# A change to a kernel

A Trainium2 kernel in Tile. Each change is traced through the code before it is run; then its result is given, and at the end why.

## The inputs

From the reference program:

~~~python
kernel_name = 'mk_conv_attn_hybrid_d4_conv_nhwc96_6cbbf9'
~~~

The reference program's inputs, by name, type and shape:

~~~text
x: float32 [4, 64, 64, 96]
L0_conv_W_in: float32 [384, 96]
L0_conv_conv_w: float32 [192, 192, 3, 3]
L0_conv_conv_b: float32 [192]
L0_conv_x_proj_w: float32 [38, 192]
L0_conv_dt_proj_w: float32 [192, 6]
L0_conv_dt_proj_b: float32 [192]
L0_conv_A_logs: float32 [192, 16]
L0_conv_Ds: float32 [192]
L0_conv_W_out: float32 [96, 192]
L1_conv_dw_kernel: float32 [3, 3, 1, 96]
L1_conv_dw_bias: float32 [96]
L1_conv_pw_kernel: float32 [1, 1, 96, 96]
L1_conv_pw_bias: float32 [96]
L1_conv_gamma: float32 [96]
L1_conv_beta: float32 [96]
L1_conv_moving_mean: float32 [96]
L1_conv_moving_var: float32 [96]
L2_attn_Wqkv: float32 [96, 288]
L2_attn_bqkv: float32 [288]
L2_attn_Wff: float32 [96, 96]
L2_attn_bff: float32 [96]
L2_ffn_W1: float32 [384, 96]
L2_ffn_b1: float32 [384]
L2_ffn_W2: float32 [96, 384]
L2_ffn_b2: float32 [96]
L3_attn_w1: float32 [192, 96]
L3_attn_bn1_gamma: float32 [192]
L3_attn_bn1_beta: float32 [192]
L3_attn_bn1_mean: float32 [192]
L3_attn_bn1_var: float32 [192]
L3_attn_r: float32 [192, 192]
L3_attn_i: float32 [192, 192]
L3_attn_rb: float32 [192]
L3_attn_ib: float32 [192]
L3_attn_w2: float32 [96, 192]
L3_attn_bn2_gamma: float32 [96]
L3_attn_bn2_beta: float32 [96]
L3_attn_bn2_mean: float32 [96]
L3_attn_bn2_var: float32 [96]
L3_ffn_W1: float32 [384, 96]
L3_ffn_b1: float32 [384]
L3_ffn_W2: float32 [96, 384]
L3_ffn_b2: float32 [96]
~~~

## The kernel

This version passes the check below.

~~~python
from contextlib import ExitStack
import numpy as np
import concourse.bass as bass
import concourse.tile as tile
from concourse import mybir
from concourse._compat import with_exitstack
F32 = mybir.dt.float32
F16 = mybir.dt.float16
F8 = mybir.dt.float8e5
AF = mybir.ActivationFunctionType
ALU = mybir.AluOpType
PSUM = bass.MemoryType.PSUM
DRAM = bass.MemoryType.DRAM
NB = 4
HW = 64
L = HW * HW
C = 96
DI = 192
NS = 16
NG = DI // 8
RK = 6
BLK = 512
NBLK = L // BLK
RPB = BLK // HW
HID = 384
N1 = 64
def conv_taps():
    return [(1, 1)] + [(y, x) for y in range(3) for x in range(3) if (y, x) != (1, 1)]
def tap_window(ky, kx, r0):
    dy, dx = ky - 1, kx - 1
    ra, rb = max(0, -dy - r0), min(RPB, HW - dy - r0)
    ca, cb = max(0, -dx), min(HW, HW - dx)
    return dy, dx, ra, rb, ca, cb
CH = 1024
NCH = L // CH
@with_exitstack
def layer0(ctx: ExitStack, tc: tile.TileContext, a: dict, x1):
    nc = tc.nc
    cp = ctx.enter_context(tc.tile_pool(name="a_const", bufs=1))
    big = ctx.enter_context(tc.tile_pool(name="a_big", bufs=1))
    wk = ctx.enter_context(tc.tile_pool(name="a_work", bufs=1))
    dr = ctx.enter_context(tc.tile_pool(name="a_dram", bufs=1, space=DRAM))
    ps = ctx.enter_context(tc.tile_pool(name="a_psum", bufs=1, space=PSUM))
    def const(name, shape, src):
        t = cp.tile(shape, F32, tag=name, name=name)
        nc.sync.dma_start(t, src)
        return t
    gavg = const("gavg", [C, C], a["gavg"])
    w_in = const("w_in", [C, 2 * DI], a["w_inT"])
    conv_w = const("conv_w", [C, 2, 9, DI], a["convT"])
    conv_b = const("conv_b", [C, 2], a["conv_b"])
    xproj = const("xproj", [C, 2, RK + 2 * NS], a["xprojT"])
    dt_w = const("dt_w", [RK, DI], a["dt_wT"])
    dt_b = const("dt_b", [C, 2], a["dt_b"])
    w_out = const("w_out", [C, 2, C], a["w_outT"])
    red = const("red", [128, 32], a["red"])
    d4 = const("d4", [C, 2], a["ds"])
    nega = const("nega", [128, NG], a["a_logs"])
    nc.vector.tensor_scalar(d4, d4, 4.0, None, ALU.mult)
    nc.scalar.activation(nega, nega, AF.Exp)
    one = cp.tile([C, 2], F32, tag="one", name="one")
    nc.vector.memset(one[:, 0:1], 1.0)
    nc.vector.memset(one[:, 1:2], -1.0)
    nc.vector.tensor_scalar(nega, nega, -1.0, None, ALU.mult)
    def dram(name, shape):
        return [dr.tile(shape, F32, tag=f"{name}{b}", name=f"{name}{b}") for b in range(NB)]
    delta_s = [dram("delta_s", [DI, L]), dram("deltaT_s", [DI, L])]
    du_s = [dram("du_s", [DI, L]), dram("duT_s", [DI, L])]
    bc_s = [dram("bc_s", [2 * NS, L]), dram("bcT_s", [2 * NS, L])]
    y_s = [dram("y_s", [DI, L]), dram("yT_s", [DI, L])]
    y2_s = dram("y2_s", [DI, L])
    ud_s = dram("ud_s", [DI, L])
    sz_s = dram("sz_s", [DI, L])
    def k2(name, shape=(C, BLK)):
        return wk.tile(list(shape), F32, tag="k2", name=name, bufs=11)
    def k10(name):
        return wk.tile([C, RPB + 2, HW], F32, tag="k10", name=name, bufs=2)
    def pre_psum(name, rows=C, cols=BLK):
        t = ps.tile([128, BLK], F32, tag="pre", name=name, bufs=3)
        return t[:rows, :cols]
    ordered = [False]
    def natural_exp():
        ins = nc.scalar.preload_act_table_set("natural_log_exp_and_others")
        if not ordered[0]:
            tc.keep_in_program_order(ins)
    def turn(src, dst):
        n = src.shape[0]
        yield "short"
        t = wk.tile([C, L], F32, tag="turn", name="turn")
        nc.sync.dma_start(t[:n, :], src)
        for q in range(NCH):
            yield "short"
            o = wk.tile([C, CH], F32, tag="turned", name="turned", bufs=2)
            w = CH // HW
            nc.scalar.copy(
                o[:n, :].rearrange("p (w h) -> p w h", h=HW),
                t[:n, :].rearrange("p (h w) -> p w h", w=HW)[:, q * w : (q + 1) * w, :],
            )
            nc.scalar.dma_start(dst[:, q * CH : (q + 1) * CH], o[:n, :])
    def pre(b):
        x = a["xT"][:, b * L : (b + 1) * L]
        stats = wk.tile([C, NBLK, 6], F32, tag="stats", name="stats")
        for i in range(0, NBLK, 2):
            yield "short"
            for k in (i, i + 1):
                xs = k2("xs")
                nc.sync.dma_start(xs, x[:, k * BLK : (k + 1) * BLK])
                nc.vector.bn_stats(stats[:, k, :], xs)
        yield "short"
        mv = wk.tile([C, 2], F32, tag="mv", name="mv")
        nc.vector.bn_aggr(mv, stats.rearrange("p a b -> p (a b)"))
        gn = wk.tile([C, 4], F32, tag="gn", name="gn", bufs=2)
        pm = pre_psum("pm", C, 1)
        nc.tensor.matmul(pm, lhsT=gavg, rhs=mv[:, 0:1], start=True, stop=True)
        yield "short"
        nc.vector.tensor_copy(gn[:, 2:3], pm)
        nc.vector.tensor_tensor(gn[:, 3:4], mv[:, 0:1], gn[:, 2:3], ALU.subtract)
        nc.vector.tensor_tensor(gn[:, 3:4], gn[:, 3:4], gn[:, 3:4], ALU.mult)
        nc.vector.tensor_tensor(gn[:, 3:4], gn[:, 3:4], mv[:, 1:2], ALU.add)
        pv = pre_psum("pv", C, 1)
        nc.tensor.matmul(pv, lhsT=gavg, rhs=gn[:, 3:4], start=True, stop=True)
        yield "short"
        nc.vector.tensor_scalar(gn[:, 3:4], pv, 1e-5, None, ALU.add)
        yield "long"
        nc.scalar.activation(gn[:, 3:4], gn[:, 3:4], AF.Sqrt)
        natural_exp()
        yield "short"
        nc.vector.reciprocal(gn[:, 0:1], gn[:, 3:4])
        nc.vector.tensor_tensor(gn[:, 1:2], gn[:, 2:3], gn[:, 0:1], ALU.mult)
        nc.vector.tensor_scalar(gn[:, 1:2], gn[:, 1:2], -1.0, None, ALU.mult)
        def rows_of(i):
            r0 = RPB * i
            return r0, max(r0 - 1, 0), min(r0 + RPB + 1, HW)
        def load_x(i):
            _, lo, hi = rows_of(i)
            xb = k10("xb")
            nc.sync.dma_start(
                xb[:, : hi - lo, :], x[:, lo * HW : hi * HW].rearrange("p (r w) -> p r w", w=HW)
            )
            return xb
        nxt = load_x(0)
        late = []
        for i in range(NBLK):
            r0, lo, hi = rows_of(i)
            n = hi - lo
            cols = slice(i * BLK, (i + 1) * BLK)
            def store(dst, src):
                late.append((dst, src))
            def flush():
                for dst, src in late:
                    nc.sync.dma_start(dst, src)
                late.clear()
            yield "short"
            flush()
            xb = nxt
            nc.scalar.activation(
                xb[:, :n, :], xb[:, :n, :], AF.Identity, scale=gn[:, 0:1], bias=gn[:, 1:2]
            )
            if i + 1 < NBLK:
                nxt = load_x(i + 1)
            xp = wk.tile([C, 2, RPB + 2, HW], F32, tag="xp", name="xp")
            parts = ((0, 5), (5, n))
            def project(c):
                ps_ = []
                for ra, rb in parts:
                    p = pre_psum("p_xp", C, (rb - ra) * HW)
                    nc.tensor.matmul(
                        p, lhsT=w_in[:, c * C : (c + 1) * C], rhs=xb[:, ra:rb, :],
                        start=True, stop=True,
                    )
                    ps_.append(p)
                return ps_
            def projected(c, ps_):
                for (ra, rb), p in zip(parts, ps_):
                    nc.scalar.copy(xp[:, c, ra:rb, :], p.rearrange("p (r w) -> p r w", w=HW))
            p0 = project(0)
            yield "short"
            projected(0, p0)
            p1 = project(1)
            yield "short"
            projected(1, p1)
            u = wk.tile([C, 2, BLK], F32, tag="u", name="u", bufs=2)
            def conv(oc):
                p = pre_psum("p_conv")
                pr = p.rearrange("p (r w) -> p r w", w=HW)
                todo = [(t, kc) for t in conv_taps() for kc in range(2)]
                for k, ((ky, kx), kc) in enumerate(todo):
                    dy, dx, ra, rb, ca, cb = tap_window(ky, kx, r0)
                    at = r0 + dy - lo
                    nc.tensor.matmul(
                        pr[:, ra:rb, ca:cb],
                        lhsT=conv_w[:, kc, ky * 3 + kx, oc * C : (oc + 1) * C],
                        rhs=xp[:, kc, at + ra : at + rb, ca + dx : cb + dx],
                        start=(k == 0), stop=(k == len(todo) - 1),
                    )
                return p
            def gate(c):
                p = pre_psum("p_z")
                nc.tensor.matmul(
                    p, lhsT=w_in[:, DI + c * C : DI + (c + 1) * C],
                    rhs=xb[:, r0 - lo : r0 - lo + RPB, :], start=True, stop=True,
                )
                return p
            pc = [conv(0)]
            yield "short"
            pc.append(conv(1))
            yield "short"
            pz = [gate(0)]
            yield "long"
            nc.scalar.activation(u[:, 0, :], pc[0], AF.Silu, bias=conv_b[:, 0:1])
            pz.append(gate(1))
            nc.scalar.activation(u[:, 1, :], pc[1], AF.Silu, bias=conv_b[:, 1:2])
            for c in range(2):
                sz = k2("sz")
                nc.scalar.activation(sz, pz[c], AF.Silu)
                nc.scalar.dma_start(sz_s[b][c * C : (c + 1) * C, cols], sz)
            natural_exp()
            yield "short"
            for c in range(2):
                ud = k2("ud")
                nc.scalar.mul(ud, u[:, c, :], d4[:, c : c + 1])
                nc.scalar.dma_start(ud_s[b][c * C : (c + 1) * C, cols], ud)
            px = pre_psum("p_xd", RK + 2 * NS)
            for c in range(2):
                nc.tensor.matmul(
                    px, lhsT=xproj[:, c, :], rhs=u[:, c, :], start=(c == 0), stop=(c == 1)
                )
            yield "short"
            xd = k2("xd", (RK + 2 * NS, BLK))
            nc.scalar.copy(xd, px)
            nc.scalar.dma_start(bc_s[0][b][:, cols], xd[RK : RK + 2 * NS, :])
            def step(c):
                p = pre_psum("p_dt")
                nc.tensor.matmul(
                    p, lhsT=dt_w[:, c * C : (c + 1) * C], rhs=xd[:RK, :], start=True, stop=True
                )
                return p
            def exponentials(c, p):
                e, r = k2("e"), k2("r")
                nc.scalar.activation(e, p, AF.Abs, bias=dt_b[:, c : c + 1])
                nc.scalar.activation(r, p, AF.Relu, bias=dt_b[:, c : c + 1])
                nc.scalar.activation(e, e, AF.Exp, scale=-1.0)
                return e, r
            def logarithms(e):
                w, lg = k2("w"), k2("lg")
                nc.scalar.activation(w, e, AF.Identity, bias=one[:, 0:1])
                nc.scalar.activation(lg, w, AF.Ln)
                nc.scalar.activation(w, w, AF.Identity, bias=one[:, 1:2])
                return w, lg
            def sums(c, e, r, w, lg):
                rows = slice(c * C, (c + 1) * C)
                nc.gpsimd.tensor_tensor(w, w, e, ALU.subtract)
                nc.gpsimd.tensor_tensor(r, r, lg, ALU.add)
                yield "short"
                nc.gpsimd.tensor_tensor(r, r, w, ALU.subtract)
                store(delta_s[0][b][rows, cols], r)
                du = k2("du")
                nc.gpsimd.tensor_tensor(du, r, u[:, c, :], ALU.mult)
                store(du_s[0][b][rows, cols], du)
            pd = step(0)
            yield "short"
            e0, r0_ = exponentials(0, pd)
            pd = step(1)
            yield "short"
            w0, lg0 = logarithms(e0)
            yield "short"
            e1, r1 = exponentials(1, pd)
            for k in sums(0, e0, r0_, w0, lg0):
                yield k
                flush()
                w1, lg1 = logarithms(e1)
            yield "short"
            flush()
            for k in sums(1, e1, r1, w1, lg1):
                yield k
        yield "short"
        flush()
    def turns(b):
        yield from turn(bc_s[0][b], bc_s[1][b])
        for c in range(2):
            rows = slice(c * C, (c + 1) * C)
            yield from turn(delta_s[0][b][rows, :], delta_s[1][b][rows, :])
            yield from turn(du_s[0][b][rows, :], du_s[1][b][rows, :])
    def turn_back(b):
        for c in range(2):
            rows = slice(c * C, (c + 1) * C)
            yield from turn(y_s[1][b][rows, :], y2_s[b][rows, :])
    def post(b):
        def load(i, c):
            rows, cols = slice(c * C, (c + 1) * C), slice(i * BLK, (i + 1) * BLK)
            ts = []
            for name, src in (("y_in", y_s[0]), ("u_in", ud_s), ("y2_in", y2_s), ("sz_in", sz_s)):
                t = k2(name)
                nc.sync.dma_start(t, src[b][rows, cols])
                ts.append(t)
            return ts
        yield "short"
        held = load(0, 0)
        for i in range(NBLK):
            cols = slice(i * BLK, (i + 1) * BLK)
            p = pre_psum("p_out")
            for c in range(2):
                yield "short"
                y, u, y2, sz = held
                if (i, c) != (NBLK - 1, 1):
                    held = load(i + c, 1 - c)
                nc.gpsimd.tensor_tensor(y, y, u, ALU.add)
                nc.gpsimd.tensor_tensor(y, y, y2, ALU.add)
                yield "short"
                nc.gpsimd.tensor_tensor(y, y, sz, ALU.mult)
                nc.tensor.matmul(p, lhsT=w_out[:, c, :], rhs=y, start=(c == 0), stop=(c == 1))
            xr = k2("xr")
            nc.sync.dma_start(xr, a["xT"][:, b * L + i * BLK : b * L + (i + 1) * BLK])
            yield "short"
            nc.vector.tensor_tensor(xr, p, xr, ALU.add)
            nc.scalar.activation(xr, xr, AF.Relu)
            nc.scalar.dma_start(x1[b][:, cols], xr)
    def chunk(q):
        return slice(q * CH, (q + 1) * CH)
    halves = [(b, o) for b in range(NB) for o in ((0, 1) if b < NB - 1 else (1, 0))]
    phases = [(b, g, o) for b, o in halves for g in range(NG)]
    N = len(phases)
    dls, Bs, Ss, reps, pys = {}, {}, {}, {}, {}
    def load_delta(n, q):
        if n < N:
            b, g, o = phases[n]
            t = dls[n, q] = big.tile([128, CH], F32, tag="dl", name="dl", bufs=6)
            nc.sync.dma_start(
                t, delta_s[o][b][g * 8 : g * 8 + 8, chunk(q)].unsqueeze(0).broadcast_to([NS, 8, CH])
            )
    def load_du(n, q):
        if n < N:
            b, g, o = phases[n]
            t = Bs[n, q] = big.tile([128, CH], F32, tag="B", name="B", bufs=8)
            nc.sync.dma_start(
                t, du_s[o][b][g * 8 : g * 8 + 8, chunk(q)].unsqueeze(0).broadcast_to([NS, 8, CH])
            )
    def load_rep(h, k, q):
        if h < len(halves):
            b, o = halves[h]
            t = reps[h, k, q] = big.tile([128, CH], F32, tag=f"rep{k}", name=f"rep{k}", bufs=NCH)
            nc.sync.dma_start(
                t,
                bc_s[o][b][k * NS : (k + 1) * NS, chunk(q)].unsqueeze(1).broadcast_to([NS, 8, CH]),
            )
    def times_b(n, q):
        if n < N:
            nc.gpsimd.tensor_tensor(Bs[n, q], Bs[n, q], reps[n // NG, 0, q], ALU.mult)
    def times_c(n, q):
        if n >= 0:
            nc.gpsimd.tensor_tensor(Ss[n, q], Ss[n, q], reps[n // NG, 1, q], ALU.mult)
    def decay(n, q):
        if n < N:
            pa = ps.tile([128, CH], F32, tag="pa", name="pa", bufs=2)
            g = phases[n][1]
            nc.scalar.activation(pa, dls[n, q], AF.Exp, scale=nega[:, g : g + 1])
            return pa
    def reduce(n, q):
        if n < 0:
            return
        if q % 2 == 1:
            pys[n, q // 2] = ps.tile([128, BLK], F32, tag="py", name="py")
        py = pys[n, q // 2]
        for k in range(2):
            at = 32 * (2 * (q % 2) + k)
            nc.tensor.matmul(
                py[at : at + 32, :], lhsT=red, rhs=Ss[n, q][:, k * BLK : (k + 1) * BLK],
                start=True, stop=True,
            )
    def result(n, half):
        if n < 0:
            return
        b, g, o = phases[n]
        ys = wk.tile([128, BLK], F32, tag="ys", name="ys", bufs=2)
        nc.scalar.copy(ys, pys.pop((n, half)))
        for j in range(4):
            i = 4 * half + j
            nc.scalar.dma_start(
                y_s[o][b][g * 8 : g * 8 + 8, i * BLK : (i + 1) * BLK], ys[32 * j : 32 * j + 8, :]
            )
    aside = []
    first = []
    def piece(long=True):
        while aside:
            if not first:
                first.append(next(aside[0], None))
            if first[0] == "long" and not long:
                return False
            if first.pop() is not None:
                first.append(next(aside[0], None))
                return True
            aside.pop(0)
        return False
    def surroundings(h):
        b, o = halves[h]
        if h % 2 == 0:
            if h == 0:
                yield from turns(0)
            if b > 0:
                yield from turn_back(b - 1)
                yield from post(b - 1)
            if b + 1 < NB:
                yield from pre(b + 1)
                yield from turns(b + 1)
        elif b + 1 == NB:
            yield from turn_back(b)
    for _ in pre(0):
        pass
    for q in range(NCH):
        load_rep(0, 0, q)
        load_du(0, q)
        load_delta(0, q)
        times_b(0, q)
    for q in range(NCH):
        load_rep(0, 1, q)
        load_du(1, q)
    with tc.manual_schedule():
        ordered[0] = True
        pa = decay(0, 0)
        last = {}
        for n in range(N + 1):
            h = n // NG
            end = n == N
            for q in range(NCH):
                if q == 0:
                    load_du(n + 1, 3) if n > 0 else None
                if q < 2:
                    load_delta(n + 1, q)
                if n % NG == 0 and n > 0 and q > 0:
                    load_rep(h, 1, q - 1)
                later = decay(n, q + 1) if q < 3 else decay(n, 2)
                if q == 0:
                    times_c(n - 1, 0)
                times_b(n + 1, q)
                if q == 0:
                    result(n - 1, 1)
                if q < 2:
                    reduce(n - 1, 1 - q)
                if q == 2:
                    result(n - 1, 0)
                if end:
                    continue
                s = Ss[n, q] = big.tile([128, CH], F32, tag="S", name="S", bufs=6)
                nc.vector.tensor_tensor_scan(
                    s, pa, Bs[n, q], Ss[n, q - 1][:, CH - 1 : CH] if q else 0.0, ALU.mult, ALU.add
                )
                if q < 3:
                    pa = later
                last[0] = later
            if end:
                break
            if n % NG == 0 and n > 0:
                load_rep(h, 1, 3)
            if n % NG == 1:
                aside.append(surroundings(h))
            for k, q in enumerate(reversed(range(NCH))):
                if k < 2:
                    load_delta(n + 1, 2 + k)
                if k > 0:
                    load_du(n + 2, k - 1)
                if n % NG == NG - 2:
                    load_rep(h + 1, 0, k)
                if k == 1:
                    pa, later = later, decay(n, 1)
                elif k == 2:
                    pa, later = later, decay(n, 0)
                elif k == 3:
                    pa, later = later, decay(n + 1, 0)
                R = Bs[n, q]
                nc.vector.tensor_tensor_scan(
                    R[:, ::-1], pa[:, ::-1], R[:, ::-1],
                    Bs[n, q + 1][:, 0:1] if k else 0.0, ALU.mult, ALU.add,
                )
                nc.vector.tensor_tensor(Ss[n, q], Ss[n, q], R, ALU.add)
                if k > 0:
                    times_c(n, q + 1)
                if k > 1:
                    reduce(n, q + 2)
                for _ in range(2 if k == 0 else 1):
                    piece(long=k == 0)
            pa = later
        while piece():
            pass
    ordered[0] = False
    for _ in post(NB - 1):
        pass
@with_exitstack
def layers123(ctx: ExitStack, tc: tile.TileContext, a: dict, x1, out):
    nc = tc.nc
    cp = ctx.enter_context(tc.tile_pool(name="b_const", bufs=1))
    big = ctx.enter_context(tc.tile_pool(name="b_big", bufs=2))
    setup = ExitStack()
    tmp = setup.enter_context(tc.tile_pool(name="b_setup", bufs=4))
    ps = ctx.enter_context(tc.tile_pool(name="b_psum", bufs=6, space=PSUM))
    def psum(name, rows=128, cols=BLK, tag="mm", bufs=6):
        return ps.tile([128, BLK], F32, tag=tag, name=name, bufs=bufs)[:rows, :cols]
    turn = [0]
    def evacuate(dst, src, relu=False):
        turn[0] ^= 1
        if turn[0]:
            nc.scalar.activation(dst, src, AF.Relu if relu else AF.Copy)
        elif relu:
            nc.vector.tensor_scalar(dst, src, 0.0, None, ALU.max)
        else:
            nc.vector.tensor_copy(dst, src)
    def const(name, shape, src):
        t = cp.tile(shape, F32, tag=name, name=name)
        nc.sync.dma_start(t, src)
        return t
    def scratch(name, shape):
        return tmp.tile(shape, F32, tag="w_tmp", name=name)
    ident = const("ident", [128, 128], a["ident"])
    mean_w = const("mean_w", [C, C], a["mean_w"])
    head_mask = const("head_mask", [C, C], a["head_mask"])
    dft1 = const("dft1", [128, 2, N1], a["dft1"])
    idft1 = const("idft1", [128, 2, N1], a["idft1"])
    def rsqrt(t, eps):
        nc.vector.tensor_scalar(t, t, eps, None, ALU.add)
        nc.scalar.activation(t, t, AF.Sqrt)
        nc.vector.reciprocal(t, t)
    pw = const("pw", [C, C], a["pw"])
    dw = const("dw", [C, 9], a["dw"])
    l1v = const("l1v", [C, 6], a["l1v"])
    taps = cp.tile([C, 9, C], F32, tag="taps", name="taps")
    for t in range(9):
        nc.vector.tensor_scalar(taps[:, t, :], pw, dw[:, t : t + 1], None, ALU.mult)
    l1s = cp.tile([C, 2], F32, tag="l1s", name="l1s")
    nc.vector.tensor_copy(l1s[:, 0:1], l1v[:, 5:6])
    rsqrt(l1s[:, 0:1], 1e-3)
    nc.vector.tensor_tensor(l1s[:, 0:1], l1s[:, 0:1], l1v[:, 2:3], ALU.mult)
    p = psum("p_dwb", C, 1)
    nc.tensor.matmul(p, lhsT=pw, rhs=l1v[:, 0:1], start=True, stop=True)
    nc.vector.tensor_tensor(l1s[:, 1:2], p, l1v[:, 1:2], ALU.add)
    nc.vector.tensor_tensor(l1s[:, 1:2], l1s[:, 1:2], l1v[:, 4:5], ALU.subtract)
    nc.vector.tensor_tensor(l1s[:, 1:2], l1s[:, 1:2], l1s[:, 0:1], ALU.mult)
    nc.vector.tensor_tensor(l1s[:, 1:2], l1s[:, 1:2], l1v[:, 3:4], ALU.add)
    wk_a = const("wk_a", [C + 1, C], a["wk_a"])
    wv_a = const("wv_a", [C + 1, C], a["wv_a"])
    wqT = const("wqT", [C, C], a["wqT"])
    bq = const("bq", [C, 1], a["bq"])
    wff = const("wff", [C, C], a["wff"])
    bff = const("bff", [C, 1], a["bff"])
    def quantised(name, shape, src):
        t = scratch(name + "_f", shape)
        nc.sync.dma_start(t, src)
        q = cp.tile(shape, F8, tag=name, name=name)
        nc.vector.tensor_copy(q, t, saturate=False)
        return q
    def ffn_weights(n):
        w1 = quantised(f"w1_{n}", [C, HID], a[f"{n}_W1T"])
        w2 = quantised(f"w2_{n}", [128, 3, C], a[f"{n}_W2T"])
        biases = []
        for k, shape in (("b1", [128, 3]), ("b2", [C, 1])):
            q = quantised(f"{k}q_{n}", shape, a[f"{n}_{k}"])
            t = cp.tile(shape, F32, tag=f"{k}_{n}", name=f"{k}_{n}")
            nc.vector.tensor_copy(t, q)
            biases.append(t)
        return w1, w2, *biases
    ffn2 = ffn_weights("L2")
    ffn3 = ffn_weights("L3")
    w1s = cp.tile([C + 1, DI], F32, tag="w1s", name="w1s")
    bn1 = {k: scratch(f"bn1_{k}", [C + 1, DI]) for k in ("gamma", "beta", "mean", "var")}
    for k, t in bn1.items():
        nc.sync.dma_start(t, a[f"bn1_{k}"].broadcast_to([C + 1, DI]))
    nc.sync.dma_start(w1s[0:C, :], a["w1T"])
    rsqrt(bn1["var"], 1e-5)
    nc.vector.tensor_tensor(bn1["gamma"], bn1["gamma"], bn1["var"], ALU.mult)
    nc.vector.tensor_tensor(w1s[0:C, :], w1s[0:C, :], bn1["gamma"][0:C, :], ALU.mult)
    nc.vector.tensor_tensor(bn1["mean"], bn1["mean"], bn1["gamma"], ALU.mult)
    nc.vector.tensor_tensor(bn1["beta"], bn1["beta"], bn1["mean"], ALU.subtract)
    nc.vector.tensor_copy(w1s[C : C + 1, :], bn1["beta"][C : C + 1, :])
    filt = cp.tile([128, DI], F32, tag="filt", name="filt")
    nc.sync.dma_start(filt[0:N1, :], a["rd"].broadcast_to([N1, DI]))
    nc.sync.dma_start(filt[N1:128, :], a["idg"].broadcast_to([N1, DI]))
    imp = cp.tile([128, DI], F32, tag="imp", name="imp")
    nc.vector.memset(imp, 0.0)
    nc.sync.dma_start(imp[0:1, :], a["rb"])
    nc.sync.dma_start(imp[N1 : N1 + 1, :], a["ib"])
    nc.vector.tensor_scalar(imp, imp, float(N1), None, ALU.mult)
    w2a = const("w2a", [128, C], a["w2T"][0:128, :])
    w2b = const("w2b", [N1, C], a["w2T"][128:DI, :])
    bn2 = const("bn2", [C, 4], a["bn2"])
    s2 = cp.tile([C, 2], F32, tag="s2", name="s2")
    nc.vector.tensor_copy(s2[:, 0:1], bn2[:, 3:4])
    rsqrt(s2[:, 0:1], 1e-5)
    nc.vector.tensor_tensor(s2[:, 0:1], s2[:, 0:1], bn2[:, 0:1], ALU.mult)
    nc.vector.tensor_tensor(s2[:, 1:2], bn2[:, 2:3], s2[:, 0:1], ALU.mult)
    nc.vector.tensor_tensor(s2[:, 1:2], bn2[:, 1:2], s2[:, 1:2], ALU.subtract)
    setup.close()
    wk = ctx.enter_context(tc.tile_pool(name="b_work", bufs=2))
    def blk(i):
        return slice(i * BLK, (i + 1) * BLK)
    def b16(name):
        return big.tile([128, L], F32, tag="b16", name=name, bufs=2)
    def layer1(b, t):
        x = b16("x1")
        for h in range(2):
            nc.sync.dma_start(x[:C, h * L // 2 : (h + 1) * L // 2], x1[b][:, h * L // 2 : (h + 1) * L // 2])
        x3 = x[:C, :].rearrange("p (r w) -> p r w", w=HW)
        for i in range(NBLK):
            r0 = i * RPB
            p = psum("p_l1", C)
            p3 = p.rearrange("p (r w) -> p r w", w=HW)
            for k, (ky, kx) in enumerate(conv_taps()):
                dy, dx, ra, rb, ca, cb = tap_window(ky, kx, r0)
                nc.tensor.matmul(
                    p3[:, ra:rb, ca:cb], lhsT=taps[:, ky * 3 + kx, :],
                    rhs=x3[:, r0 + dy + ra : r0 + dy + rb, ca + dx : cb + dx],
                    start=(k == 0), stop=(k == 8),
                )
            nc.scalar.activation(t[:, blk(i)], p, AF.Identity, scale=l1s[:, 0:1], bias=l1s[:, 1:2])
    def layernorm(t, dst):
        xc = dst if dst.dtype == F32 else b16("xc")[:C, :]
        for h in range(2):
            half = range(h * NBLK // 2, (h + 1) * NBLK // 2)
            pv = psum("p_var", 128, 16, tag="acc", bufs=2)
            for i in half:
                pm = psum("p_mean", C)
                nc.tensor.matmul(pm, lhsT=mean_w, rhs=t[:, blk(i)], start=True, stop=True)
                nc.vector.tensor_tensor(xc[:, blk(i)], t[:, blk(i)], pm, ALU.subtract)
                sq = wk.tile([C, BLK], F32, tag="sq", name="sq")
                nc.scalar.activation(sq, xc[:, blk(i)], AF.Square)
                for j in range(4):
                    k = (i - half[0]) * 4 + j
                    nc.tensor.matmul(
                        pv[:, k : k + 1], lhsT=sq[:, j * 128 : (j + 1) * 128],
                        rhs=mean_w[:, 0:1], start=True, stop=True,
                    )
            rs = wk.tile([128, 16], F32, tag="rs", name="rs")
            nc.vector.tensor_scalar(rs, pv, 1e-5, None, ALU.add)
            nc.scalar.activation(rs, rs, AF.Sqrt)
            nc.vector.reciprocal(rs, rs)
            for i in half:
                pr = psum("p_rstd", C)
                for j in range(4):
                    k = (i - half[0]) * 4 + j
                    nc.tensor.matmul(
                        pr[:, j * 128 : (j + 1) * 128],
                        lhsT=rs[:, k : k + 1].broadcast_to([128, C]), rhs=ident,
                        start=True, stop=True,
                    )
                if dst.dtype == F32:
                    nc.vector.tensor_tensor(dst[:, blk(i)], xc[:, blk(i)], pr, ALU.mult)
                else:
                    nc.vector.tensor_tensor(
                        dst[:, blk(i)], xc[:, blk(i)], pr, ALU.mult, saturate=False
                    )
    def attention(t):
        ln = b16("ln_a")[:C, :]
        layernorm(t, ln)
        pg = psum("p_gram", C + 1, C + 1, tag="acc", bufs=2)
        for i in range(NBLK):
            pt = psum("p_tok", 128, 4 * C).rearrange("p (j c) -> p j c", c=C)
            for j in range(4):
                at = i * BLK + j * 128
                nc.tensor.transpose(pt[:, j, :], ln[:, at : at + 128], ident[:C, :C])
            lt = wk.tile([128, 4, C + 1], F32, tag="lt", name="lt")
            nc.gpsimd.memset(lt[:, :, C : C + 1], 1.0)
            evacuate(lt[:, :, 0:C], pt)
            for j in range(4):
                nc.tensor.matmul(
                    pg, lhsT=lt[:, j, :], rhs=lt[:, j, :],
                    start=(i == 0 and j == 0), stop=(i == NBLK - 1 and j == 3),
                )
        def small(name, rows, cols=C):
            return wk.tile([rows, cols], F32, tag="at", name=name, bufs=4)
        def product(name, rows, lhsT, rhs):
            p = psum("p_" + name, rows, C)
            nc.tensor.matmul(p, lhsT=lhsT, rhs=rhs, start=True, stop=True)
            return p
        gram = small("gram", C + 1, C + 1)
        nc.vector.tensor_copy(gram, pg)
        gk = small("gk", C + 1)
        nc.vector.tensor_copy(gk, product("gk", C + 1, gram, wk_a))
        vk = small("vk", C)
        nc.vector.tensor_tensor(vk, product("vk", C, wv_a, gk), head_mask, ALU.mult)
        kvw = small("kvw", C)
        nc.vector.tensor_copy(kvw, product("kvw", C, vk, wff))
        m = small("m", C)
        nc.vector.tensor_copy(m, product("m", C, wqT, kvw))
        bias = wk.tile([C, 1], F32, tag="at_bias", name="at_bias")
        pb = psum("p_bias", C, 1)
        nc.tensor.matmul(pb, lhsT=kvw, rhs=bq, start=True, stop=True)
        nc.vector.tensor_tensor(bias, pb, bff, ALU.add)
        for i in range(NBLK):
            p = psum("p_att", C)
            nc.tensor.matmul(p, lhsT=m, rhs=ln[:, blk(i)], start=True, stop=True)
            nc.vector.scalar_tensor_tensor(
                t[:, blk(i)], p, bias, t[:, blk(i)], ALU.add, ALU.add
            )
    def feed_forward(t, weights, done=None):
        w1, w2, b1, b2 = weights
        q = wk.tile([C, L], F8, tag="q8", name="q8", bufs=1)
        layernorm(t, q)
        for i in range(NBLK):
            y = wk.tile([128, 3, BLK], F16, tag="y16", name="y16")
            for j in range(3):
                p = psum("p_f1")
                nc.tensor.matmul(
                    p, lhsT=w1[:, j * 128 : (j + 1) * 128], rhs=q[:, blk(i)],
                    start=True, stop=True,
                )
                nc.scalar.copy(y[:, j, :], p)
                nc.vector.tensor_scalar(y[:, j, :], y[:, j, :], b1[:, j : j + 1], None, ALU.add)
            h = wk.tile([128, 3, BLK], F8, tag="h8", name="h8")
            nc.vector.tensor_scalar(h, y, 0.0, None, ALU.max, saturate=False)
            p = psum("p_f2", C)
            for j in range(3):
                nc.tensor.matmul(
                    p, lhsT=w2[:, j, :], rhs=h[:, j, :], start=(j == 0), stop=(j == 2)
                )
            z = wk.tile([C, BLK], F16, tag="z16", name="z16")
            nc.scalar.copy(z, p)
            nc.vector.tensor_scalar(z, z, b2, None, ALU.add)
            nc.vector.tensor_tensor(t[:, blk(i)], t[:, blk(i)], z, ALU.add)
            if done is not None:
                done(i)
    def spectral(t):
        ln = b16("ln_s")
        nc.gpsimd.memset(ln[C : C + 1, :], 1.0)
        layernorm(t, ln[:C, :])
        ln3 = ln[: C + 1, :].rearrange("p (n1 n2) -> p n1 n2", n2=N1)
        zs = []
        for hc in range(3):
            hs = slice(hc * N1, (hc + 1) * N1)
            hb = big.tile([128, N1, N1], F32, tag="hb", name="hb", bufs=2)
            for n0 in range(0, N1, 8):
                p = psum("p_h").rearrange("p (n h) -> p n h", h=N1)
                for j in range(8):
                    for half in (0, N1):
                        nc.tensor.matmul(
                            p[half : half + N1, j, :], lhsT=ln3[:, :, n0 + j], rhs=w1s[:, hs],
                            start=True, stop=True,
                        )
                nc.vector.scalar_tensor_tensor(
                    hb[:, n0 : n0 + 8, :], p, 0.0,
                    filt[:, hs].unsqueeze(1).broadcast_to([128, 8, N1]), ALU.max, ALU.mult,
                )
            nc.vector.tensor_tensor(hb[:, 0, :], hb[:, 0, :], imp[:, hs], ALU.add)
            z = big.tile([128, N1, N1], F32, tag="z", name="z", bufs=3)
            for h0 in range(0, N1, 8):
                p = psum("p_dft1").rearrange("p (h k) -> p h k", k=N1)
                for j in range(8):
                    for ri in range(2):
                        nc.tensor.matmul(
                            p[ri * N1 : (ri + 1) * N1, j, :], lhsT=hb[:, :, h0 + j],
                            rhs=dft1[:, ri, :], start=True, stop=True,
                        )
                evacuate(z[:, :, h0 : h0 + 8], p.rearrange("p h k -> p k h"))
            zs.append(z)
        os_ = [
            big.tile([128, N1, C // 2], F32, tag="hb", name=f"o{k}", bufs=2) for k in range(2)
        ]
        for k0 in range(0, N1, 4):
            if k0 % 8 == 0:
                tw = wk.tile([128, 8, 128], F32, tag="tw", name="tw")
                nc.sync.dma_start(tw, a["dft2"][:, k0 : k0 + 8, :])
            pa = psum("p_dft2a").rearrange("p (k m) -> p k m", m=128)
            pb = psum("p_dft2b", N1).rearrange("p (k m) -> p k m", m=128)
            for j in range(4):
                for hc, dst in enumerate((pa[0:N1], pa[N1:128], pb)):
                    nc.tensor.matmul(
                        dst[:, j, :], lhsT=zs[hc][:, k0 + j, :], rhs=tw[:, k0 % 8 + j, :],
                        start=True, stop=True,
                    )
            ya = wk.tile([128, 4, 128], F32, tag="ya", name="ya")
            yb = wk.tile([N1, 4, 128], F32, tag="yb", name="yb")
            evacuate(ya, pa, relu=True)
            evacuate(yb, pb, relu=True)
            po = psum("p_o", 128, 4 * C).rearrange("p (k c) -> p k c", c=C)
            for j in range(4):
                nc.tensor.matmul(po[:, j, :], lhsT=ya[:, j, :], rhs=w2a, start=True, stop=False)
                nc.tensor.matmul(po[:, j, :], lhsT=yb[:, j, :], rhs=w2b, start=False, stop=True)
            for k in range(2):
                evacuate(os_[k][:, k0 : k0 + 4, :], po[:, :, k * C // 2 : (k + 1) * C // 2])
        vs = [big.tile([128, N1 // 2, C], F32, tag="z", name=f"v{k}", bufs=3) for k in range(2)]
        for c0 in range(0, C, 8):
            p = psum("p_idft1").rearrange("p (c n) -> p c n", n=N1)
            for j in range(8):
                c = c0 + j
                for ri in range(2):
                    nc.tensor.matmul(
                        p[ri * N1 : (ri + 1) * N1, j, :],
                        lhsT=os_[c // (C // 2)][:, :, c % (C // 2)],
                        rhs=idft1[:, ri, :], start=True, stop=True,
                    )
            for k in range(2):
                evacuate(
                    vs[k][:, :, c0 : c0 + 8],
                    p[:, :, k * N1 // 2 : (k + 1) * N1 // 2].rearrange("p c n -> p n c"),
                )
        t3 = t.rearrange("p (n1 n2) -> p n2 n1", n2=N1)
        for n0 in range(0, N1, 8):
            tw = wk.tile([128, 8, N1], F32, tag="itw", name="itw")
            nc.sync.dma_start(tw, a["idft2"][:, n0 : n0 + 8, :])
            p = psum("p_idft2", C).rearrange("p (n m) -> p n m", m=N1)
            for j in range(8):
                n = n0 + j
                nc.tensor.matmul(
                    p[:, j, :], lhsT=vs[n // (N1 // 2)][:, n % (N1 // 2), :], rhs=tw[:, j, :],
                    start=True, stop=True,
                )
            o = wk.tile([C, 8, N1], F32, tag="o_bn", name="o_bn")
            nc.scalar.activation(o, p, AF.Identity, scale=s2[:, 0:1], bias=s2[:, 1:2])
            nc.vector.tensor_tensor(
                t3[:, n0 : n0 + 8, :], t3[:, n0 : n0 + 8, :], o, ALU.add
            )
    for b in range(NB):
        t = big.tile([C, L], F32, tag="t", name="t", bufs=2)
        layer1(b, t)
        attention(t)
        feed_forward(t, ffn2)
        spectral(t)
        def store(i):
            nc.sync.dma_start(out[:, b * L + i * BLK : b * L + (i + 1) * BLK], t[:, blk(i)])
        feed_forward(t, ffn3, store)
def kernel_body(tc: tile.TileContext, a: dict, out):
    with tc.tile_pool(name="x1", bufs=1, space=DRAM) as dr:
        x1 = [dr.tile([C, L], F32, tag=f"x1_{b}", name=f"x1_{b}") for b in range(NB)]
        layer0(tc, a, x1)
        layers123(tc, a, x1, out)
def host_layout(i):
    f = lambda v: np.ascontiguousarray(v)
    cols = lambda v, n: f(v.reshape(n, -1).T)
    o = {}
    o["xT"] = f(i["x"].reshape(NB * L, C).T)
    o["w_inT"] = f(i["L0_conv_W_in"].T)
    w = i["L0_conv_conv_w"].reshape(DI, 2, C, 9)
    o["convT"] = f(w.transpose(2, 1, 3, 0))
    o["conv_b"] = cols(i["L0_conv_conv_b"], 2)
    o["xprojT"] = f(i["L0_conv_x_proj_w"].reshape(RK + 2 * NS, 2, C).transpose(2, 1, 0))
    o["dt_wT"] = f(i["L0_conv_dt_proj_w"].T)
    o["dt_b"] = cols(i["L0_conv_dt_proj_b"], 2)
    o["a_logs"] = f(i["L0_conv_A_logs"].reshape(NG, 8, NS).transpose(2, 1, 0).reshape(128, NG))
    o["ds"] = cols(i["L0_conv_Ds"], 2)
    o["w_outT"] = f(i["L0_conv_W_out"].reshape(C, 2, C).transpose(2, 1, 0))
    ch = np.arange(C) // 3
    o["gavg"] = (ch[:, None] == ch[None, :]).astype(np.float32) / np.float32(3)
    o["red"] = (np.arange(128)[:, None] % 8 == np.arange(32)[None, :]).astype(np.float32)
    o["ident"] = np.eye(128, dtype=np.float32)
    o["mean_w"] = np.full((C, C), 1.0 / C, np.float32)
    head = np.arange(C) // 16
    o["head_mask"] = (head[:, None] == head[None, :]).astype(np.float32) * np.float32(16**-0.5)
    o["pw"] = f(i["L1_conv_pw_kernel"].reshape(C, C))
    o["dw"] = f(i["L1_conv_dw_kernel"].reshape(9, C).T)
    o["l1v"] = f(
        np.stack(
            [i["L1_conv_" + k] for k in ("dw_bias", "pw_bias", "gamma", "beta", "moving_mean", "moving_var")],
            axis=1,
        )
    )
    w, v = i["L2_attn_Wqkv"], i["L2_attn_bqkv"]
    o["wk_a"] = f(np.concatenate([w[:, C : 2 * C], v[None, C : 2 * C]]))
    o["wv_a"] = f(np.concatenate([w[:, 2 * C :], v[None, 2 * C :]]))
    o["wqT"] = f(w[:, :C].T)
    o["bq"] = f(v[:C].reshape(C, 1))
    o["wff"] = f(i["L2_attn_Wff"])
    o["bff"] = f(i["L2_attn_bff"].reshape(C, 1))
    for n in ("L2", "L3"):
        o[f"{n}_W1T"] = f(i[f"{n}_ffn_W1"].T)
        o[f"{n}_W2T"] = f(i[f"{n}_ffn_W2"].reshape(C, 3, 128).transpose(2, 1, 0))
        o[f"{n}_b1"] = cols(i[f"{n}_ffn_b1"], 3)
        o[f"{n}_b2"] = f(i[f"{n}_ffn_b2"].reshape(C, 1))
    for k in ("gamma", "beta", "mean", "var"):
        o[f"bn1_{k}"] = f(i[f"L3_attn_bn1_{k}"].reshape(1, DI))
    o["w1T"] = f(i["L3_attn_w1"].T)
    o["rd"] = f(np.diagonal(i["L3_attn_r"]).reshape(1, DI))
    o["idg"] = f(np.diagonal(i["L3_attn_i"]).reshape(1, DI))
    o["rb"] = f(i["L3_attn_rb"].reshape(1, DI))
    o["ib"] = f(i["L3_attn_ib"].reshape(1, DI))
    o["w2T"] = f(i["L3_attn_w2"].T)
    o["bn2"] = f(np.stack([i["L3_attn_bn2_" + k] for k in ("gamma", "beta", "mean", "var")], axis=1))
    n = np.arange(N1)
    turn = lambda k: np.exp(2j * np.pi * (k % L) / L)
    def pairs(m, axis):
        return f(
            np.concatenate(
                [np.concatenate([m.real, m.imag], axis), np.concatenate([-m.imag, m.real], axis)]
            ).astype(np.float32)
        )
    e = turn(L // N1 * n[:, None] * n[None, :])
    o["dft1"] = pairs(e.conj()[:, None, :], 1)
    o["idft1"] = pairs(e[:, None, :], 1)
    m = turn(n[:, None, None] * (n[None, :, None] + N1 * n[None, None, :])) / N1
    o["dft2"] = pairs(m.conj(), 2)
    m = turn(n[:, None, None] * (N1 * n[None, None, :] + n[None, :, None])) / N1
    o["idft2"] = f(np.concatenate([m.real, -m.imag]).astype(np.float32))
    return o
def kernel(**inputs):
    import concourse.bacc as bacc
    from concourse.bass_utils import run_bass_kernel_spmd
    nc = bacc.Bacc("TRN2", target_bir_lowering=False, num_devices=1)
    arrays, args = {}, {}
    for name, v in host_layout({k: np.asarray(v) for k, v in inputs.items()}).items():
        arrays[f"in_{name}"] = v
        args[name] = nc.dram_tensor(
            f"in_{name}", v.shape, mybir.dt.from_np(v.dtype), kind="ExternalInput"
        ).ap()
    out = nc.dram_tensor("out_0", (C, NB * L), F32, kind="ExternalOutput").ap()
    with tile.TileContext(nc) as tc:
        kernel_body(tc, args, out)
    r = run_bass_kernel_spmd(nc, [arrays], core_ids=[0])
    return np.ascontiguousarray(np.asarray(r.results[0]["out_0"]).T).reshape(NB, HW, HW, C)
~~~

## The check

Each version is built for the chip and then run in the instruction-level simulator with its race detector on. The run must end, and the outputs must be finite and agree with the reference within bounds. A version can fail by a data race, a semaphore race, a deadlock, NaN or inf, wrong values, a read of memory that it has not written, or a refusal by the build. The simulator fills memory that was never written with NaN and refuses most reads of bytes that still belong to an earlier tile. Tile gives a tile its slot at its first write; tiles of one tag take their slots in the order in which the code first writes them, while other ready work may be reordered; a deadlock over slots is found when the kernel is built. The race detector takes semaphore waits and drains, with what follows from them, as order. Queue order serves between TensorE's matmuls and transposes, except in the row-tile case below; on another engine it does not order a compute instruction's write after an earlier compute instruction's read, whatever the distance. It also counts as data races, when nothing orders them, two engines on one PSUM bank and 32-partition quadrant, reads included; two matmuls from different row tiles of one tiling mode into one bank and quadrant; and two Pool instructions in which different Q7 cores both read or both write the same 16 partitions, the cores being counted from each operand's start partition. A wait on an engine's compute instruction covers its earlier compute instructions. Most reads of SBUF or PSUM bytes last written under another tensor's name are refused, padding included.

## Change 1, to the kernel above

~~~diff
--- before.py
+++ after.py
@@ -100,12 +100,14 @@
     def pre(b):
         x = a["xT"][:, b * L : (b + 1) * L]
         stats = wk.tile([C, NBLK, 6], F32, tag="stats", name="stats")
-        for i in range(0, NBLK, 2):
-            yield "short"
-            for k in (i, i + 1):
-                xs = k2("xs")
-                nc.sync.dma_start(xs, x[:, k * BLK : (k + 1) * BLK])
-                nc.vector.bn_stats(stats[:, k, :], xs)
+        held = []
+        for i in range(NBLK + 2):
+            yield "short"
+            if i >= 2:
+                nc.vector.bn_stats(stats[:, i - 2, :], held[i - 2])
+            if i < NBLK:
+                held.append(k2("xs"))
+                nc.sync.dma_start(held[i], x[:, i * BLK : (i + 1) * BLK])
         yield "short"
         mv = wk.tile([C, 2], F32, tag="mv", name="mv")
         nc.vector.bn_aggr(mv, stats.rearrange("p a b -> p (a b)"))
@@ -182,9 +184,12 @@
             u = wk.tile([C, 2, BLK], F32, tag="u", name="u", bufs=2)
             def conv(oc):
                 p = pre_psum("p_conv")
+                pc.append(p)
                 pr = p.rearrange("p (r w) -> p r w", w=HW)
                 todo = [(t, kc) for t in conv_taps() for kc in range(2)]
                 for k, ((ky, kx), kc) in enumerate(todo):
+                    if k % 3 == 0:
+                        yield "matmul"
                     dy, dx, ra, rb, ca, cb = tap_window(ky, kx, r0)
                     at = r0 + dy - lo
                     nc.tensor.matmul(
@@ -193,7 +198,6 @@
                         rhs=xp[:, kc, at + ra : at + rb, ca + dx : cb + dx],
                         start=(k == 0), stop=(k == len(todo) - 1),
                     )
-                return p
             def gate(c):
                 p = pre_psum("p_z")
                 nc.tensor.matmul(
@@ -201,10 +205,10 @@
                     rhs=xb[:, r0 - lo : r0 - lo + RPB, :], start=True, stop=True,
                 )
                 return p
-            pc = [conv(0)]
-            yield "short"
-            pc.append(conv(1))
-            yield "short"
+            pc = []
+            yield from conv(0)
+            yield from conv(1)
+            yield "matmul"
             pz = [gate(0)]
             yield "long"
             nc.scalar.activation(u[:, 0, :], pc[0], AF.Silu, bias=conv_b[:, 0:1])
@@ -320,7 +324,7 @@
     halves = [(b, o) for b in range(NB) for o in ((0, 1) if b < NB - 1 else (1, 0))]
     phases = [(b, g, o) for b, o in halves for g in range(NG)]
     N = len(phases)
-    dls, Bs, Ss, reps, pys = {}, {}, {}, {}, {}
+    dls, Bs, Ss, reps, pys, yss = {}, {}, {}, {}, {}, {}
     def load_delta(n, q):
         if n < N:
             b, g, o = phases[n]
@@ -368,29 +372,33 @@
                 start=True, stop=True,
             )
     def result(n, half):
+        if n >= 0:
+            ys = yss[n, half] = wk.tile([128, BLK], F32, tag="ys", name="ys", bufs=2)
+            nc.scalar.copy(ys, pys.pop((n, half)))
+    def store_result(n, half):
         if n < 0:
             return
         b, g, o = phases[n]
-        ys = wk.tile([128, BLK], F32, tag="ys", name="ys", bufs=2)
-        nc.scalar.copy(ys, pys.pop((n, half)))
+        ys = yss.pop((n, half))
         for j in range(4):
             i = 4 * half + j
-            nc.scalar.dma_start(
+            nc.sync.dma_start(
                 y_s[o][b][g * 8 : g * 8 + 8, i * BLK : (i + 1) * BLK], ys[32 * j : 32 * j + 8, :]
             )
     aside = []
     first = []
-    def piece(long=True):
+    def pieces(**most):
         while aside:
             if not first:
                 first.append(next(aside[0], None))
-            if first[0] == "long" and not long:
-                return False
-            if first.pop() is not None:
+            if first[0] is None:
+                first.pop()
+                aside.pop(0); print("done at", phases[len(Ss)//4-1] if Ss else None, len(Ss)//4-1)
+            elif most.get(first[0], 0) == 0:
+                return
+            else:
+                most[first.pop()] -= 1
                 first.append(next(aside[0], None))
-                return True
-            aside.pop(0)
-        return False
     def surroundings(h):
         b, o = halves[h]
         if h % 2 == 0:
@@ -417,7 +425,6 @@
     with tc.manual_schedule():
         ordered[0] = True
         pa = decay(0, 0)
-        last = {}
         for n in range(N + 1):
             h = n // NG
             end = n == N
@@ -434,6 +441,10 @@
                 times_b(n + 1, q)
                 if q == 0:
                     result(n - 1, 1)
+                if q == 1:
+                    store_result(n - 1, 1)
+                if q == 3:
+                    store_result(n - 1, 0)
                 if q < 2:
                     reduce(n - 1, 1 - q)
                 if q == 2:
@@ -446,7 +457,7 @@
                 )
                 if q < 3:
                     pa = later
-                last[0] = later
+                pieces(matmul=1)
             if end:
                 break
             if n % NG == 0 and n > 0:
@@ -466,21 +477,25 @@
                     pa, later = later, decay(n, 0)
                 elif k == 3:
                     pa, later = later, decay(n + 1, 0)
-                R = Bs[n, q]
                 nc.vector.tensor_tensor_scan(
-                    R[:, ::-1], pa[:, ::-1], R[:, ::-1],
-                    Bs[n, q + 1][:, 0:1] if k else 0.0, ALU.mult, ALU.add,
-                )
-                nc.vector.tensor_tensor(Ss[n, q], Ss[n, q], R, ALU.add)
+                    pa[:, ::-1], pa[:, ::-1], Bs[n, q][:, ::-1],
+                    edge if k else 0.0, ALU.mult, ALU.add,
+                )
+                if k < 3:
+                    edge = wk.tile([128, 1], F32, tag="edge", name="edge", bufs=2)
+                    nc.vector.tensor_copy(edge, pa[:, 0:1])
+                nc.vector.tensor_tensor(Ss[n, q], Ss[n, q], pa, ALU.add)
                 if k > 0:
                     times_c(n, q + 1)
                 if k > 1:
                     reduce(n, q + 2)
-                for _ in range(2 if k == 0 else 1):
-                    piece(long=k == 0)
+                if k == 0:
+                    pieces(matmul=1, short=2, long=1)
+                else:
+                    pieces(matmul=1, short=1)
             pa = later
-        while piece():
-            pass
+        while aside:
+            pieces(matmul=9, short=9, long=9)
     ordered[0] = False
     for _ in post(NB - 1):
         pass
~~~

### Trace

1. The hunks, in order.
   - `pre` statistics: the loop runs `NBLK + 2` = 10 times with one "short" yield each (before: 4). `held` keeps tiles of tag `k2`.
   - `conv` becomes a generator that appends its PSUM tile to `pc` and yields "matmul" every third matmul.
   - The call site uses `yield from conv(0)`, `conv(1)`, then a "matmul" yield.
   - `yss` is added. `result` is split into a ScalarE copy and `store_result`, whose DMAs go on sync.
   - `piece` becomes `pieces(**most)`, a budget per kind, with a print. `last` goes.
   - `pieces(matmul=1)` is added in each forward trip.
   - The backward scan writes `pa` (PSUM) in place of `Bs`, with a new `edge` [128,1] tile, bufs=2.
   - The backward budgets are matmul=1, short=2, long=1 at k=0 and matmul=1, short=1 otherwise. The tail loop drains everything.

2. Backward scan operands. The inputs are `pa` (PSUM) and `Bs` (SBUF), so only one tensor comes from PSUM, and the output is fp32 there. The add reads `Ss` and `pa`, again one PSUM tensor. Is `pa` of q=3 still intact at k=0? The forward scan at q=3 only reads it (output `s`), and `later` goes to the other of two slots. At k=1 `decay(n, 1)` takes the k=0 slot and follows the add and the `edge` copy in program order, so Tile has the readers to wait for. `edge` at k holds column 0 of chunk q+1, the last value of its reversed scan, which equals the old `Bs[n, q + 1][:, 0:1]`. `edge` alternates two slots. The operands are sound.

3. Results. `result(n-1, 1)` at q=0 is followed by its store at q=1, and `result(n-1, 0)` at q=2 by its store at q=3. All four come before `if end: continue`, so n=N stores too. Two `ys` slots suffice, since each store precedes the second next copy. Sync waits only for earlier instructions here.

4. PSUM tag `pre` (3 slots): conv0, conv1 and gate0 hold three. `gate(1)` follows the Silu that reads `pc[0]`. `pc` is bound before either generator runs. No change in slot order.

5. Since `pieces` decides when DRAM stores are emitted, does background work still finish before the main loop loads it? One phase n offers: four forward calls (F) of one matmul, then K0 (1 matmul, 2 short, 1 long) and K1 to K3 (1 matmul, 1 short each). A phase thus gives 5 shorts, 8 matmuls and 1 long, in strict order.

6. Yields per `pre` block: 3 shorts, 6+6+1 = 13 matmuls, 1 long, then 8 shorts (four single yields after the long through `logarithms(e0)`, one before `e1`, one in `sums(0)`, one before `sums(1)`, one in it). Run from the long at K0 of phase P: K0 takes L, S4, S5; K1 to K3 take S6 to S8. P+1: S9, S10, S11, then S1, S2 of the next block. P+2: K0 takes S3 and M1, K1 to K3 take M2 to M4. P+3: M5 to M12. P+4: M13 in F0, L at K0. The period is 4 phases per block. Formerly 13 shorts and 1 long at 5 pieces a phase gave 3.

7. Other counts: one `turn` is 1+4 = 5 shorts; `turns` is five of them, 25; `turn_back` 10; `post` 1+8·5 = 41; the `pre` header 10+3 shorts, a long, a short; one last short flushes.

8. First trip, h=0, appended at n=1: `turns(0)` n=1–5; statistics n=6–7; mean and variance n=8; header long n=9; the long of block 0 at n=11, of block 7 at n=39; flush n=40; `turns(1)` ends at n=45. Batch 1 loads start at n=46. In time.

9. Middle trip, h=2, appended at n=49: `turn_back(0)` n=49–50; `post(0)` to n=59; statistics to n=61; header long n=62; block longs n=64 to n=92; the final flush at n=93, K2. The loads for phase 96 begin at n=94 (`load_du(n + 2, k - 1)`) and use o=0, stored by `pre` itself. In time by one phase. `turns(2)` runs on to n=98, before half 5 needs it.

10. Last such trip, h=4, appended at n=97, starting at n=98 K3 behind that tail: `turn_back(1)` to n=100; `post(1)` to n=108; statistics n=109–110; header long n=112; block longs n=114 to n=142; flush n=143 K2; `turns(3)` from n=143 K3 to about n=148.

11. What does half 6 need? `halves` gives `(1, 0)` for b = NB−1, so half 6 is (3, 1) and reads the transposed tensors first. Its phases start at n=144. At n=142 (n % 24 = 22) `load_rep(h + 1, 0, k)` reads `bc_s[1][3]`, and `load_du(144, ...)` reads `du_s[1][3]`. Their only writers are the `dst` DMAs of `turns(3)`, emitted from n=143–144 onward. `times_b` of phase 144 runs at n=143, also ahead of it.

12. Could Tile hold the loads back for the later stores? A dependency is formed from accesses already traced; a store emitted afterwards becomes a write after a read. Could a miscount close the gap? The lag is 1 to 6 phases, and even without the two-phase backlog from step 9 the transposes end near n=146, against 142. The old rates (4 statistics shorts, 3 phases per block) end near n=139, in agreement with the version that passes.

13. Remaining places. The print index `len(Ss)//4-1` stays within `phases`. SBUF growth is two tiny `edge` slots. `while aside` drains, since each call consumes something. These close.

14. Weighing: the arithmetic, slots and stores trace clean. The slower background schedule makes the batch 3 transposed loads precede every write of those DRAM tiles, on any timing, because the order is fixed in the emitted program. The forecast is a read of never-written memory in `bc_s[1][3]` or `du_s[1][3]`; NaN would be its consequence if the read itself went unrefused.

Verdict before the run: it reads memory that it has not written, or goes out of bounds (chance of passing: 6 in 100).

### Result

The version produced NaN or inf.

~~~text
NonfiniteError: bcT_s3_126 has 131072 nan elements, 100%
~~~

## Trying a fix

Steps 10 and 11 found this fault. `bcT_s3_126` is batch 3's `bc_s[1][3]`, 32 by 4096 = 131072 elements, all NaN: `load_rep` reads it at n=142, while `turns(3)` writes it only from n=143. A larger backward matmul budget restores three phases per `pre` block.

~~~diff
--- before.py
+++ after.py
@@ -491,7 +491,7 @@
                     reduce(n, q + 2)
                 if k == 0:
-                    pieces(matmul=1, short=2, long=1)
+                    pieces(matmul=2, short=2, long=1)
                 else:
-                    pieces(matmul=1, short=1)
+                    pieces(matmul=2, short=1)
             pa = later
         while aside:
~~~

The 13 matmul yields now take 8 in one backward half, 4 in the next forward half and 1 at K0, where the long follows. Batch 3's block longs fall at n=112 to n=133, its flush at n=134, and `turns(3)` ends at n=139, before n=142. Slot order within the generator and space are unchanged. A miscount has at least two phases of room; a race hidden behind the NaN is the remaining risk. Chance of passing: 88 in 100.

The patched version passed the check.

The run confirms that batch 3's transposed tensors are stored before their loads; it was not run on a chip. The patch cures that fault and gives up part of the fine spread: a backward call may emit six convolution matmuls, not three. The forecast's "8 in one backward half, 4 in the next forward half and 1 at K0" fails for block 0, which takes 4, 4 and 5. The sentence before the patch that `turns(3)` writes `bc_s[1][3]` from n=143 is early by one phase: its piece at n=143, K3 only loads the source, and the first store is emitted at n=144. The two budget lines were not run separately. The `print` in `pieces` could go too.

## Why change 1 failed

The deciding rule comes from the code: the bytes of a DRAM tile that a load reads must be stored earlier in the emitted order than that load.

Before change 1 these loads were safe by the count alone: the statistics took 4 pieces and a block 3 phases, so `turns(3)` ended at n=138. The repair is likewise a matter of count, not a dependency.

A chip would be harmed: by the emitted order, B would be stale DRAM contents (not run).

The trace in hindsight. The cause was reached. Steps 6, 10 and 11 decided it, and their counts recount exactly. Step 12's lag of up to 6 phases is too long: the channels stored last, at n=147 and n=148, are first loaded from n=154, and the longest lag is four phases, from the `du_s[1][3]` load at n=142 to its store at n=146. For the same reason step 14 is false in saying that the loads precede every write: that holds for `bc_s[1][3]`, but the later `du_s[1][3]` loads follow their stores.

Step 14 put a read of never-written memory first, with NaN only if that read went unrefused, and the verdict line took the former; the outcome it named was wrong, for the run gave NaN. It also bears out step 12's answer that Tile does not hold the load back for a later store.

By count the first reads of `du_s[1][3]` share the fault, and so do those of `delta_s[1][3]`, which steps 11 and 14 leave out: `load_delta` reads it at n=143 and its first store comes at n=145. The message names only `bcT_s3`; in the patched version `turns(3)` ends at n=139, ahead of all three.

To carry over. When background work is cut into more or differently budgeted pieces, count pieces per phase through to the last batch, backlog included, and compare, for each range of a DRAM tile, the phase of its store with that of its first prefetch.
